# A change to a kernel

A Trainium2 kernel in Tile for eight cores. Each change is traced through the code before it is run; then its result is given, and at the end why.

## The inputs

From the reference program:

~~~python
kernel_name = 'mk_seq_preln_d1_jaxref_r8_7dae99'
_drawn_inputs = setup_float32
def setup_float32(seed: int=0):
    np.random.seed(seed)
    _w = jnp.asarray
    def _L0_attn_setup():
        import jax, jax.numpy as jnp
        import numpy as np
        import math
        DIM_EMB = 128
        DIM_QK = 128
        DIM_V = 128
        NORM_FACT = 1.0 / math.sqrt(DIM_EMB)
        key = jax.random.key(0)
        k0, k1, k2, k3 = jax.random.split(key, 4)
        x = jax.random.normal(k0, (4, 512, DIM_EMB), dtype=jnp.float32)
        s = 1.0 / math.sqrt(DIM_EMB)
        Wq = jax.random.uniform(k1, (DIM_QK, DIM_EMB), jnp.float32, -s, s)
        Wk = jax.random.uniform(k2, (DIM_QK, DIM_EMB), jnp.float32, -s, s)
        Wv = jax.random.uniform(k3, (DIM_V, DIM_EMB), jnp.float32, -s, s)
        return {'x': x, 'Wq': Wq, 'Wk': Wk, 'Wv': Wv}
    _L0_attn_in = _L0_attn_setup()
    def _L0_ffn_setup():
        import jax, jax.numpy as jnp
        import numpy as np
        B, S, D, E = (4, 256, 128, 8)
        H = 2 * D
        key = jax.random.key(0)
        ks = jax.random.split(key, 7)
        s_d = 1.0 / np.sqrt(D)
        s_h = 1.0 / np.sqrt(H)
        return {'x': jax.random.normal(ks[0], (B, S, D), dtype=jnp.float32), 'w_router': jax.random.normal(ks[1], (D, E), dtype=jnp.float32) * s_d, 'b_router': jnp.zeros((E,), dtype=jnp.float32), 'w1': jax.random.normal(ks[2], (E, D, H), dtype=jnp.float32) * s_d, 'b1': jnp.zeros((E, H), dtype=jnp.float32), 'w2': jax.random.normal(ks[3], (E, H, D), dtype=jnp.float32) * s_h, 'b2': jnp.zeros((E, D), dtype=jnp.float32)}
    _L0_ffn_in = _L0_ffn_setup()
    _d = {'L0_attn_x': _L0_attn_in['x'], 'L0_attn_Wq': _L0_attn_in['Wq'], 'L0_attn_Wk': _L0_attn_in['Wk'], 'L0_attn_Wv': _L0_attn_in['Wv'], 'L0_ffn_w_router': _L0_ffn_in['w_router'], 'L0_ffn_b_router': _L0_ffn_in['b_router'], 'L0_ffn_w1': _L0_ffn_in['w1'], 'L0_ffn_b1': _L0_ffn_in['b1'], 'L0_ffn_w2': _L0_ffn_in['w2'], 'L0_ffn_b2': _L0_ffn_in['b2']}
    _x0 = _d['L0_attn_x']
    _d['L0_attn_x'] = jax.random.normal(jax.random.fold_in(jax.random.key(0), 1), (4, 1024, 128), dtype=_x0.dtype)
    del _x0
    return _d
def setup_float32(seed=0):
    import zlib
    import numpy as np
    out = dict(_drawn_inputs(seed))
    spreads = {'L0_ffn_b_router': (0.0, 0.1), 'L0_ffn_b1': (0.0, 0.305), 'L0_ffn_b2': (0.0, 0.1)}
    factors = {}
    for name, (base, spread) in spreads.items():
        noise = np.random.default_rng([zlib.crc32(name.encode()), seed]).standard_normal(out[name].shape)
        drawn = base * np.exp(spread * noise) if base else spread * noise
        out[name] = jnp.asarray(drawn.astype(out[name].dtype))
    for name, factor in factors.items():
        out[name] = (out[name] * factor).astype(out[name].dtype)
    return out
def setup_inputs():
    return {k: jnp.asarray(v).astype(jnp.bfloat16) for k, v in setup_float32(0).items()}
~~~

## The kernel

This version passes the check below.

~~~python
import math
import concourse.bass as bass
from concourse import mybir
from concourse.kernels.custom_comms.operand import get_peer_info
from concourse.libnrt import PhysicalAddress, logical_to_physical_core_id
BF = mybir.dt.bfloat16
F32 = mybir.dt.float32
ACTF = mybir.ActivationFunctionType
ALU = mybir.AluOpType
AX = mybir.AxisListType
EPS = 1e-5
BIG = 1e30
I32 = mybir.dt.int32
PM = (5, 2)
NP = max(PM)
LO = min(PM)
ON_DVE = {(0, 5), (0, 6), (1, 4), (1, 5)}
ENG = (mybir.EngineType.PE, mybir.EngineType.Activation, mybir.EngineType.DVE)
ORDERED = {*ENG, mybir.EngineType.Pool}
NORM2 = 43.0
ON_POOL = {(0, 7), (1, 6), (1, 7)}
R128 = math.sqrt(128.0)
def input_shard_spec():
    return {"L0_attn_x": (("core_a", "core_b"), None, None)}
def kernel(tc, ins, outs):
    nc = tc.nc
    out = outs[0]
    x = ins["L0_attn_x"]
    with (
        tc.sbuf_pool(name="const", bufs=1) as cp,
        tc.sbuf_pool(name="work", bufs=1) as wp,
        tc.psum_pool(name="ps", bufs=1) as pp,
    ):
        def acc(name, dt=F32):
            return pp.tile([128, 512 if dt == F32 else 1024], dt, name=name, tag="acc", bufs=8)
        x_sb = wp.tile([128, 8, 128], BF, name="x_sb")
        xv = x[0].rearrange("(h g p j) d -> h p g (j d)", h=2, g=2, p=128, j=2)
        for h in range(2):
            nc.sync.dma_start(
                out=x_sb[:, 4 * h : 4 * h + 4, :].rearrange("p (g j) d -> p g (j d)", g=2), in_=xv[h])
        nc.scalar.preload_act_table_set("natural_log_exp_and_others")
        wq = cp.tile([128, 128], BF, name="wq")
        wk = cp.tile([128, 128], BF, name="wk")
        wv = cp.tile([128, 128], BF, name="wv")
        nc.scalar.dma_start(out=wq[:], in_=ins["L0_attn_Wq"][:, :])
        nc.scalar.dma_start(out=wk[:], in_=ins["L0_attn_Wk"][:, :])
        nc.scalar.dma_start(out=wv[:], in_=ins["L0_attn_Wv"][:, :])
        w1 = cp.tile([128, 8, 256], BF, name="w1")
        w2 = cp.tile([128, 8, 2, 128], BF, name="w2")
        wr = cp.tile([128, 8], BF, name="wr")
        nc.sync.dma_start(out=w2[:], in_=ins["L0_ffn_w2"].rearrange("e (p c) d -> p e c d", c=2))
        nc.sync.dma_start(out=w1[:], in_=ins["L0_ffn_w1"].rearrange("e d h -> d e h"))
        nc.sync.dma_start(out=wr[:], in_=ins["L0_ffn_w_router"][:, :])
        zz = cp.tile([128, 512], BF, name="zz")
        nc.vector.memset(zz[:], 0.0)
        ones = cp.tile([128, 128], BF, name="ones")
        nc.vector.memset(ones[:], 1.0)
        epsc = cp.tile([128, 1], F32, name="epsc")
        nc.gpsimd.memset(epsc[:], EPS)
        ident = cp.tile([128, 128], BF, name="ident")
        nc.gpsimd.memset(ident[:], 0.0)
        nc.gpsimd.affine_select(
            out=ident[:], in_=ident[:], compare_op=ALU.not_equal, fill=1.0, base=0,
            pattern=[[-1, 128]], channel_multiplier=1,
        )
        def warm(n, name):
            d_ps = acc(name)
            for _ in range(n):
                nc.tensor.matmul(d_ps[:, 0:512], lhsT=zz[:, 0:128], rhs=zz[:], start=True, stop=True)
        b1n = cp.tile([8, 256], BF, name="b1n")
        nc.gpsimd.dma_start(out=b1n[:], in_=ins["L0_ffn_b1"][:, :])
        b2p = cp.tile([128, 128], BF, name="b2p")
        nc.gpsimd.memset(b2p[:], 0.0)
        nc.gpsimd.dma_start(out=b2p[0:8, :], in_=ins["L0_ffn_b2"][:, :])
        brp = cp.tile([128, 8], BF, name="brp")
        nc.gpsimd.memset(brp[:], 0.0)
        nc.gpsimd.dma_start(out=brp[0:1, :], in_=ins["L0_ffn_b_router"][:].unsqueeze(0))
        xown = wp.tile([128, 4, 128], BF, name="xown")
        rev = cp.tile([128, 2, 8], F32, name="rev")
        pv = cp.tile([128, 1], F32, name="pv")
        eye = cp.tile([8, 8], F32, name="eye")
        neg = cp.tile([8, 8], F32, name="neg")
        pen = cp.tile([128, NP, 2, 128], BF, name="pen")
        every = [wp.tile([128, 7, 256], BF, name=f"every{g}") for g in range(2)]
        b1t = cp.tile([128, 2, 8], F32, name="b1t")
        tab = [cp.tile([128, 128], BF, name=f"tab{q}") for q in range(2)]
        tf = [cp.tile([40, 128], F32, name=f"tf{q}") for q in range(2)]
        sel = cp.tile([8, 40], BF, name="sel")
        noth = cp.tile([128, 8, 8], BF, name="noth")
        rb1 = cp.tile([128, 8, 2], BF, name="rb1")
        radj = cp.tile([128, 8 - LO, 2, 40], BF, name="radj")
        for z in (radj, pen, *tab):
            zf = z[:].bitcast(F32)
            nc.vector.memset(zf, 0.0)
        def constants():
            nc.gpsimd.iota(rev[:], pattern=[[0, 2], [-1, 8]], base=8, channel_multiplier=0,
                           allow_small_or_imprecise_dtypes=True)
            nc.gpsimd.memset(pv[:], -1.0)
            for r0 in (0, 32):
                nc.gpsimd.iota(pv[r0 : r0 + 8, :], pattern=[[0, 1]], base=8, channel_multiplier=-1,
                               allow_small_or_imprecise_dtypes=True)
            nc.gpsimd.memset(sel[:], 0.0)
            for r0 in (0, 32):
                nc.gpsimd.tensor_copy(sel[:, r0 : r0 + 8], ident[0:8, 0:8])
            nc.gpsimd.memset(noth[:], -1.0)
            nc.gpsimd.affine_select(out=noth[:], in_=noth[:], compare_op=ALU.not_equal, fill=0.0, base=0,
                                    pattern=[[1, 8], [-1, 8]], channel_multiplier=0)
        def bias_columns():
            b1_ps = acc("b1_ps", BF)
            for c in range(2):
                nc.tensor.transpose(
                    b1_ps[:, c * 8 : c * 8 + 8],
                    b1n[:].rearrange("e (p c) -> e c p", c=2)[:, c, :],
                    ident[0:8, 0:8],
                )
            return b1_ps
        def bias_rest(b1_ps):
            nc.vector.tensor_copy(b1t[:], b1_ps[:, 0:16].rearrange("p (c e) -> p c e", c=2))
            nc.gpsimd.tensor_scalar(out=rb1[:].rearrange("p e c -> p c e"), in0=b1t[:], scalar1=0.0, scalar2=None,
                                    op0=ALU.max)
            for r0 in (0, 32):
                nc.gpsimd.tensor_tensor(
                    out=radj[:, :, :, r0 : r0 + 8],
                    in0=rb1[:, LO:8, :].unsqueeze(3).to_broadcast([128, 8 - LO, 2, 8]),
                    in1=noth[:, LO:8, :].unsqueeze(2).to_broadcast([128, 8 - LO, 2, 8]), op=ALU.mult)
            nc.gpsimd.tensor_copy(eye[:], ident[0:8, 0:8])
            nc.gpsimd.tensor_scalar(out=neg[:], in0=eye[:], scalar1=-1.0, scalar2=BIG, op0=ALU.add, op1=ALU.mult)
            for e in range(NP):
                nc.gpsimd.tensor_scalar(
                    out=pen[0:8, e, :, :], in0=b1n[:].rearrange("e (p c) -> e c p", c=2),
                    scalar1=eye[:, e : e + 1], scalar2=neg[:, e : e + 1], op0=ALU.mult, op1=ALU.add)
        def bias_table(q):
            t_ps = acc(f"t_ps{q}")
            if q == 0:
                nc.tensor.matmul(t_ps[0:40, 0:128], lhsT=sel[:], rhs=b2p[0:8, :], start=True, stop=False)
            es = range(PM[0], 8) if q == 0 else range(PM[1], PM[0])
            for i, (e, c) in enumerate((e, c) for e in es for c in range(2)):
                nc.tensor.matmul(t_ps[0:40, 0:128], lhsT=radj[:, e - LO, c, :], rhs=w2[:, e, c, :],
                                 start=(q == 1 and i == 0), stop=(e == es[-1] and c == 1))
            nc.scalar.copy(tf[q][:], t_ps[0:40, 0:128])
        def split_table(q):
            if q == 1:
                nc.gpsimd.tensor_tensor(out=tf[1][:], in0=tf[1][:], in1=tf[0][:], op=ALU.add)
            nc.gpsimd.tensor_copy(tab[q][0:40, :], tf[q][:])
            nc.gpsimd.tensor_tensor(out=tab[q][32:40, :], in0=tf[q][32:40, :], in1=tab[q][32:40, :], op=ALU.subtract)
        st = wp.tile([128, 8, 3], F32, name="st")
        rs = wp.tile([128, 8], F32, name="rs")
        rl = wp.tile([128, 8], F32, name="rl")
        nm = wp.tile([128, 8], F32, name="nm")
        xh = wp.tile([128, 8, 128], BF, name="xh")
        xt = wp.tile([128, 1024], BF, name="xt")
        a_sb = cp.tile([128, 128], BF, name="a_sb")
        wvt = cp.tile([128, 128], BF, name="wvt")
        gt = wp.tile([128, 512], BF, name="gt")
        def xhat(j, eng):
            if eng is nc.scalar:
                nc.scalar.activation(xh[:, j, :], x_sb[:, j, :], ACTF.Identity,
                                     bias=nm[:, j : j + 1], scale=rs[:, j : j + 1])
            else:
                eng.tensor_scalar(
                    out=xh[:, j, :], in0=x_sb[:, j, :], scalar1=st[:, j, 1:2],
                    scalar2=rs[:, j : j + 1], op0=ALU.subtract, op1=ALU.mult)
        def neg_mean(h):
            hs = slice(4 * h, 4 * h + 4)
            nc.vector.scalar_tensor_tensor(out=nm[:, hs], in0=st[:, hs, 1], scalar=-1.0, in1=rs[:, hs],
                                           op0=ALU.mult, op1=ALU.mult)
        def front():
            half_pe = nc.tensor.partition_id() % 2
            half_g = nc.gpsimd.partition_id() % 2
            warm(6, "warm0")
            for h in range(2):
                hs = slice(4 * h, 4 * h + 4)
                for g in range(2 * h, 2 * h + 2):
                    nc.vector.bn_stats(
                        out=st[:, 2 * g : 2 * g + 2, :].rearrange("p t s -> p (t s)"),
                        in_=x_sb[:, 2 * g : 2 * g + 2, :].rearrange("p t d -> p d t"),
                    )
                nc.scalar.activation(rl[:, hs], st[:, hs, 2], ACTF.Ln, bias=epsc[:], scale=1.0 / 128.0)
                nc.scalar.activation(rs[:, hs], rl[:, hs], ACTF.Exp, scale=-0.5)
            neg_mean(0)
            for j in range(3):
                xhat(j, nc.vector)
            neg_mean(1)
            for j, eng in ((7, nc.gpsimd), (3, nc.scalar), (4, nc.vector), (5, nc.vector), (6, nc.scalar)):
                xhat(j, eng)
            nc.gpsimd.tensor_copy(xown[:], x_sb[:, bass.ds(half_g * 4, 4), :])
            constants()
            a_ps = acc("a_ps")
            nc.tensor.matmul(a_ps[:, 0:128], lhsT=wq[:], rhs=wk[:], start=True, stop=True)
            nc.scalar.copy(a_sb[:], a_ps[:, 0:128])
            xt_ps = [acc(f"xt_ps{h}", BF) for h in range(2)]
            for j in range(8):
                nc.tensor.transpose(xt_ps[j // 4][:, (j % 4) * 128 : (j % 4 + 1) * 128], xh[:, j, :], ident[:])
            wvt_ps = acc("wvt_ps", BF)
            nc.tensor.transpose(wvt_ps[:, 0:128], wv[:], ident[:])
            nc.vector.tensor_copy(xt[:, 0:512], xt_ps[0][:, 0:512])
            nc.vector.tensor_copy(xt[:, 512:1024], xt_ps[1][:, 0:512])
            b1_ps = bias_columns()
            warm(2, "warm1")
            for q, cpy in ((0, nc.scalar.copy), (1, nc.vector.tensor_copy)):
                g_ps = acc(f"g_ps{q}")
                nc.tensor.matmul(g_ps[:, 0:256], lhsT=a_sb[:], rhs=xt[:, bass.ds(half_pe * 512 + q * 256, 256)],
                                 start=True, stop=True)
                cpy(gt[:, 256 * q : 256 * q + 256], g_ps[:, 0:256])
            nc.vector.tensor_scalar(out=wvt[:], in0=wvt_ps[:, 0:128], scalar1=1.0 / R128, scalar2=None, op0=ALU.mult)
            warm(1, "warm2")
            bias_rest(b1_ps)
        va = wp.tile([128, 8, 129], BF, name="va")
        nc.gpsimd.memset(va[:, :, 128:129], 1.0)
        def values(h):
            v_ps = acc(f"v_ps{h}")
            for j in range(4):
                k = 4 * h + j
                nc.tensor.matmul(v_ps[:, j * 128 : (j + 1) * 128], lhsT=xt[:, k * 128 : (k + 1) * 128],
                                 rhs=wvt[:], start=True, stop=True)
            nc.vector.tensor_copy(va[:, 4 * h : 4 * h + 4, 0:128],
                                  v_ps[:].rearrange("p (a b) -> p a b", a=4))
        h1 = wp.tile([128, 4, 128], F32, name="h1")
        rc = wp.tile([128, 4], F32, name="rc")
        st2 = wp.tile([128, 4, 3], F32, name="st2")
        rs2 = wp.tile([128, 4], F32, name="rs2")
        rl2 = wp.tile([128, 4], F32, name="rl2")
        x2 = wp.tile([128, 4, 128], BF, name="x2")
        x2t = wp.tile([128, 512], BF, name="x2t")
        pt = wp.tile([128, 2, 8, 256], BF, name="pt")
        lmx = wp.tile([128, 4], F32, name="lmx")
        dl = wp.tile([128, 4, 8], F32, name="dl")
        sl = wp.tile([128, 4, 8], F32, name="sl")
        ixc = wp.tile([128, 4], BF, name="ixc")
        ex = wp.tile([128, 4, 8], F32, name="ex")
        pr = wp.tile([128, 4], F32, name="pr")
        prs = wp.tile([128, 4], F32, name="prs")
        oht = wp.tile([128, 512], BF, name="oht")
        ixp = {}
        x2m = wp.tile([128, 2, 8, 256], BF, name="x2m")
        hm = wp.tile([128, 2, 8, 2, 256], BF, name="hm")
        fin = [wp.tile([128, 256], BF, name=f"fin{g}") for g in range(2)]
        dg = wp.tile([128, 4, 128], BF, name="dg")
        mx = wp.tile([128, 4, 2], F32, name="mx")
        def true_max():
            for t in range(4):
                for kk in range(2):
                    l_ps = acc(f"l_ps{t}{kk}")
                    nc.tensor.matmul(l_ps[:], lhsT=gt[:, t * 128 : (t + 1) * 128],
                                     rhs=xt[:, kk * 512 : kk * 512 + 512], start=True, stop=True)
                    nc.vector.tensor_reduce(out=mx[:, t, kk : kk + 1], in_=l_ps[:], axis=AX.X, op=ALU.max)
                nc.vector.tensor_tensor(out=mx[:, t, 0:1], in0=mx[:, t, 0:1], in1=mx[:, t, 1:2], op=ALU.max)
                nc.vector.tensor_scalar(out=dg[:, t, :], in0=ident[:], scalar1=mx[:, t, 0:1], scalar2=-1.0,
                                        op0=ALU.mult, op1=ALU.mult)
        def logits(q, kk):
            lt_ps = acc(f"lt_ps{q}{kk}")
            for k2 in range(2):
                k = kk * 2 + k2
                nc.tensor.matmul(lt_ps[:, k2 * 256 : (k2 + 1) * 256], lhsT=xt[:, k * 128 : (k + 1) * 128],
                                 rhs=gt[:, q * 256 : (q + 1) * 256], start=True, stop=True)
            nc.scalar.activation(pt[:, q, 2 * kk : 2 * kk + 2, :].rearrange("p a b -> p (a b)"), lt_ps[:], ACTF.Exp)
        def shifted_logits(k):
            lt_ps = acc(f"ls_ps{k}")
            nc.tensor.matmul(lt_ps[:], lhsT=ones[:], rhs=dg[:].rearrange("p a b -> p (a b)"), start=True, stop=False)
            nc.tensor.matmul(lt_ps[:], lhsT=xt[:, k * 128 : (k + 1) * 128], rhs=gt[:], start=False, stop=True)
            nc.scalar.activation(pt[:, :, k, :], lt_ps[:].rearrange("p (q n) -> p q n", q=2), ACTF.Exp)
        ops = {}
        def slot(d, key, name, again):
            if not again:
                d[key] = acc(name)
            return d[key]
        def mix(t, again, ks=range(8)):
            q, i = t // 2, t % 2
            if ks[0] == 0:
                slot(ops, t, f"o_ps{t}", again and t > 1)
            for k in ks:
                nc.tensor.matmul(ops[t][:, 0:129], lhsT=pt[:, q, k, i * 128 : (i + 1) * 128], rhs=va[:, k, :],
                                 start=(k == 0), stop=(k == 7))
        def inverse(t):
            nc.vector.reciprocal(rc[:, t : t + 1], ops[t][:, 128:129])
        def residual(t):
            nc.vector.scalar_tensor_tensor(
                out=h1[:, t, :], in0=ops[t][:, 0:128], scalar=rc[:, t : t + 1], in1=xown[:, t, :],
                op0=ALU.mult, op1=ALU.add)
        hs = wp.tile([128, 4, 128], F32, name="hs")
        def residual_split(t):
            nc.scalar.activation(hs[:, t, :], ops[t][:, 0:128], ACTF.Copy, scale=rc[:, t : t + 1])
            nc.gpsimd.tensor_tensor(out=h1[:, t, :], in0=hs[:, t, :], in1=xown[:, t, :], op=ALU.add)
        def stats2(q):
            qs = slice(2 * q, 2 * q + 2)
            nc.vector.bn_stats(
                out=st2[:, qs, :].rearrange("p t s -> p (t s)"),
                in_=h1[:, qs, :].rearrange("p t d -> p d t"),
            )
        def xhat2(q):
            x2t_ps = acc(f"x2t_ps{q}", BF)
            for t in range(2 * q, 2 * q + 2):
                nc.vector.tensor_scalar(
                    out=x2[:, t, :], in0=h1[:, t, :], scalar1=st2[:, t, 1:2],
                    scalar2=rs2[:, t : t + 1], op0=ALU.subtract, op1=ALU.mult)
                nc.tensor.transpose(x2t_ps[:, (t - 2 * q) * 128 : (t - 2 * q + 1) * 128], x2[:, t, :], ident[:])
            return x2t_ps
        def evac2(q, x2t_ps):
            nc.vector.tensor_copy(x2t[:, 256 * q : 256 * q + 256], x2t_ps[:, 0:256])
        rps = {}
        def scores(q):
            r_ps = slot(rps, q, f"r_ps{q}", False)
            for t in range(2):
                rr = r_ps[:, t * 8 : t * 8 + 8]
                nc.tensor.matmul(rr, lhsT=x2t[:, q * 256 + t * 128 : q * 256 + (t + 1) * 128], rhs=wr[:],
                                 start=True, stop=False)
                nc.tensor.matmul(rr, lhsT=ones[:], rhs=brp[:], start=False, stop=True)
        def router(q):
            qs = slice(2 * q, 2 * q + 2)
            r_ps = rps[q]
            lg = r_ps[:, 0:16].rearrange("p (a b) -> p a b", a=2)
            nc.vector.tensor_reduce(out=lmx[:, qs], in_=lg, axis=AX.X, op=ALU.max)
            for t in range(2):
                nc.vector.scalar_tensor_tensor(out=sl[:, 2 * q + t, :], in0=lg[:, t, :],
                                               scalar=lmx[:, 2 * q + t : 2 * q + t + 1], in1=rev[:, 0, :],
                                               op0=ALU.is_ge, op1=ALU.mult)
            nc.vector.tensor_reduce(out=ixc[:, qs], in_=sl[:, qs, :], axis=AX.X, op=ALU.max)
            nc.vector.tensor_tensor(out=dl[:, qs, :], in0=lg, in1=lmx[:, qs].unsqueeze(2).to_broadcast([128, 2, 8]),
                                    op=ALU.subtract)
        ixs = wp.tile([128, 2, 256], BF, name="ixs")
        def copy_index(q):
            nc.scalar.copy(ixs[:, q, :], ixp[q][:, 0:256])
        def index(q, again=False):
            ix_ps = slot(ixp, q, f"ix_ps{q}", again)
            for t in range(2):
                nc.tensor.matmul(ix_ps[:, t * 128 : (t + 1) * 128],
                                 lhsT=ixc[:, 2 * q + t : 2 * q + t + 1].to_broadcast([128, 128]), rhs=ident[:],
                                 start=True, stop=True)
        def onehot(q):
            nc.vector.tensor_scalar(out=oht[:, q * 256 : q * 256 + 256], in0=ixp[q][:, 0:256], scalar1=pv[:],
                                    scalar2=None, op0=ALU.is_equal)
        def prob(q):
            qs = slice(2 * q, 2 * q + 2)
            nc.scalar.activation(ex[:, qs, :], dl[:, qs, :], ACTF.Exp)
            nc.vector.tensor_reduce(out=prs[:, qs], in_=ex[:, qs, :], axis=AX.X, op=ALU.add)
            nc.vector.reciprocal(pr[:, qs], prs[:, qs])
        w1v = w1[:].rearrange("p e (h c) -> p e c h", c=2)
        def masked(q, e):
            if (q, e) in ON_POOL:
                m = x2m[:, q, e, :]
                nc.gpsimd.tensor_scalar(out=m, in0=ixs[:, q, :], scalar1=float(8 - e), scalar2=None, op0=ALU.is_equal)
                nc.gpsimd.tensor_tensor(out=m, in0=m, in1=x2t[:, 256 * q : 256 * q + 256], op=ALU.mult)
                return
            nc.vector.scalar_tensor_tensor(
                out=x2m[:, q, e, :], in0=ixp[q][:, 0:256], scalar=float(8 - e),
                in1=x2t[:, 256 * q : 256 * q + 256], op0=ALU.is_equal, op1=ALU.mult)
        def layer1(q, e):
            for c in range(2):
                if c == 0 or (q, e) == (1, 7):
                    hps[q, e, c] = acc(f"h_ps{q}{e}{c}")
                else:
                    hps[q, e, c] = hps[q, e, 0]
                nc.tensor.matmul(hps[q, e, c][:, c * 256 : c * 256 + 256], lhsT=w1v[:, e, c, :], rhs=x2m[:, q, e, :],
                                 start=True, stop=True)
        def relu1(q, e):
            for c in range(2):
                hc = hps[q, e, c][:, c * 256 : c * 256 + 256]
                if (q, e) in ON_DVE or (q, e, c) == (1, 7, 1):
                    nc.vector.tensor_scalar(out=hm[:, q, e, c, :], in0=hc, scalar1=b1t[:, c, e : e + 1], scalar2=0.0,
                                            op0=ALU.add, op1=ALU.max)
                else:
                    nc.scalar.activation(hm[:, q, e, c, :], hc, ACTF.Relu, bias=b1t[:, c, e : e + 1])
        hps = {}
        def open1(q, e, again=False):
            hp = slot(hps, (q, e), f"h_ps{q}{e}", again)
            for c in range(2):
                nc.tensor.matmul(hp[:, c * 256 : c * 256 + 256], lhsT=w1v[:, e, c, :],
                                 rhs=x2t[:, 256 * q : 256 * q + 256], start=(c == 0), stop=False)
        def close1(q, e):
            hp = hps[q, e]
            for c in range(2):
                nc.tensor.matmul(hp[:, c * 256 : c * 256 + 256], lhsT=pen[:, e, c, :],
                                 rhs=oht[:, 256 * q : 256 * q + 256], start=False, stop=(c == 1))
            ho = hm[:, q, e, :, :].rearrange("p c n -> p (c n)")
            if (q, e) in ON_DVE:
                nc.vector.tensor_scalar(out=ho, in0=hp[:], scalar1=0.0, scalar2=None, op0=ALU.max)
            else:
                nc.scalar.activation(ho, hp[:], ACTF.Relu)
        yp = {}
        def layer2(q, e, last=False, ts=None):
            for t in range(2) if ts is None else ts:
                if (q, t) not in yp:
                    yp[q, t] = acc(f"y_ps{q}{t}") if q or not t else yp[q, 0]
                yt = yp[q, t][:, t * 128 : t * 128 + 128]
                own = q == 1
                for c in range(2):
                    nc.tensor.matmul(yt, lhsT=hm[:, q, e, c, t * 128 : (t + 1) * 128], rhs=w2[:, e, c, :],
                                     start=(e == 0 and c == 0 and (own or t == 0)),
                                     stop=(last and c == 1 and (own or t == 1)))
        def lookup(q):
            for t in range(2):
                nc.tensor.matmul(yp[q, t][:, t * 128 : t * 128 + 128],
                                 lhsT=oht[:, q * 256 + t * 128 : q * 256 + (t + 1) * 128], rhs=tab[q][:],
                                 start=False, stop=False)
        def finish(q):
            for t in range(2):
                nc.vector.scalar_tensor_tensor(
                    out=fin[q][:, t * 128 : t * 128 + 128], in0=yp[q, t][:, t * 128 : t * 128 + 128],
                    scalar=pr[:, 2 * q + t : 2 * q + t + 1], in1=h1[:, 2 * q + t, :], op0=ALU.mult, op1=ALU.add)
        sq = wp.tile([128, 512], BF, name="sq")
        inr = wp.tile([128, 4], BF, name="inr")
        flag = wp.tile([128, 1], I32, name="flag")
        def squares():
            nc.vector.tensor_tensor(out=sq[:], in0=gt[:], in1=gt[:], op=ALU.mult)
        def norms():
            n_ps = acc("n_ps")
            for t in range(4):
                nc.tensor.matmul(n_ps[:, t : t + 1], lhsT=sq[:, t * 128 : (t + 1) * 128], rhs=ones[:, 0:1],
                                 start=True, stop=True)
            nc.vector.tensor_scalar(out=inr[:], in0=n_ps[:, 0:4], scalar1=NORM2, scalar2=None, op0=ALU.is_le)
        def verdict():
            c_ps = acc("c_ps")
            nc.tensor.matmul(c_ps[:, 0:4], lhsT=ones[:], rhs=inr[:], start=True, stop=True)
            with nc.allow_low_precision("integers up to 512"):
                nc.vector.tensor_reduce(out=flag[:], in_=c_ps[:, 0:4], axis=AX.X, op=ALU.add)
        def stats2_act(q):
            qs = slice(2 * q, 2 * q + 2)
            nc.scalar.activation(rl2[:, qs], st2[:, qs, 2], ACTF.Ln, bias=epsc[:], scale=1.0 / 128.0)
            nc.scalar.activation(rs2[:, qs], rl2[:, qs], ACTF.Exp, scale=-0.5)
        def attend(again):
            if again:
                true_max()
                for k in range(8):
                    shifted_logits(k)
            else:
                front()
                squares()
                logits(0, 0)
                logits(0, 1)
                values(0)
                logits(0, 2)
                norms()
                values(1)
                logits(0, 3)
                logits(1, 0)
                logits(1, 1)
                verdict()
                mix(0, again, range(4))
                mix(1, again, range(4))
            for t in range(2):
                mix(t, again, range(0 if again else 4, 8))
            for t in range(2):
                inverse(t)
            for t in range(2):
                residual(t)
            if not again:
                logits(1, 2)
                logits(1, 3)
            stats2(0)
            for k in range(0, 8, 2):
                mix(2, again, range(k, k + 2))
                mix(3, again, range(k, k + 2))
            good = None if again else nc.values_load(flag[0:1, 0:1], engines=ENG, min_val=0, max_val=512)
            stats2_act(0)
            return good
        def experts():
            xa = xhat2(0)
            inverse(2)
            inverse(3)
            residual_split(2)
            residual_split(3)
            nc.gpsimd.memset(every[0][:], 0.0)
            evac2(0, xa)
            bias_table(0)
            scores(0)
            for e in range(4):
                open1(0, e)
            router(0)
            index(0)
            open1(0, 4)
            split_table(0)
            stats2(1)
            stats2_act(1)
            onehot(0)
            masked(0, 5)
            copy_index(0)
            bias_table(1)
            masked(0, 7)
            close1(0, 0)
            close1(0, 1)
            xa = xhat2(1)
            layer1(0, 5)
            close1(0, 2)
            masked(0, 6)
            evac2(1, xa)
            close1(0, 3)
            relu1(0, 5)
            scores(1)
            layer2(0, 0)
            close1(0, 4)
            layer1(0, 6)
            split_table(1)
            nc.gpsimd.memset(every[1][:], 0.0)
            router(1)
            layer2(0, 1)
            index(1)
            open1(1, 0)
            lookup(0)
            layer2(0, 2)
            onehot(1)
            masked(1, 2)
            copy_index(1)
            masked(1, 7)
            masked(1, 6)
            layer1(0, 7)
            relu1(0, 6)
            relu1(0, 7)
            open1(1, 1)
            layer2(0, 5)
            layer2(0, 3)
            close1(1, 0)
            masked(1, 3)
            layer1(1, 2)
            relu1(1, 2)
            layer2(0, 4)
            close1(1, 1)
            masked(1, 4)
            layer1(1, 3)
            relu1(1, 3)
            layer2(0, 6)
            masked(1, 5)
            prob(0)
            layer2(0, 7, True)
            layer1(1, 4)
            relu1(1, 4)
            finish(0)
            layer1(1, 5)
            relu1(1, 5)
            layer2(1, 0)
            lookup(1)
            layer1(1, 6)
            relu1(1, 6)
            layer2(1, 1)
            layer1(1, 7)
            relu1(1, 7)
            prob(1)
            for e in range(2, 7):
                layer2(1, e)
            for t in range(2):
                layer2(1, 7, True, (t,))
            finish(1)
        with tc.manual_schedule(engines=ORDERED):
            good = attend(False)
            with tc.If(good < 512):
                attend(True)
            experts()
        ov = out.rearrange("b s d -> (b s d)").rearrange("(r g p f) -> g p r f", r=8, g=2, p=128)
        with tc.collective(replica_groups=[list(range(8))], shared_outs=[e[:] for e in every], sems=2) as cc:
            for arm in tc.SwitchCoreId([mybir.EngineType.Pool], n=128):
                rank = arm.logical % 8
                base = arm.logical - rank
                pas = [PhysicalAddress.from_phys(logical_to_physical_core_id(base + r, arm.node_id_4),
                                                 node_id=arm.node_id_4) for r in range(8)]
                for g in range(2):
                    if rank:
                        peer = get_peer_info(pas[rank], pas[0])
                        cc.remote_dma(every[g][:, rank - 1, :], fin[g][:], remote_sem=cc.sems[g],
                                      pid=peer.peer_pid, routing_id=peer.peer_routing_id, dma_engine_mask=peer.peer_dma_mask)
                    else:
                        if g == 0:
                            cc.wait_entry_barrier(synchronizes=[e[:] for e in every])
                        inc = sum(bin(get_peer_info(pas[r], pas[0]).peer_dma_mask).count("1")
                                  for r in range(1, 8))
                        cc.wait_inc(cc.sems[g], inc, acquire=[every[g][:]])
        with tc.manual_schedule(engines={mybir.EngineType.SP}):
            nc.sync.dma_start(out=ov[0][:, 0, :], in_=fin[0][:])
            nc.sync.dma_start(out=ov[0][:, 1:8, :], in_=every[0][:])
            nc.sync.dma_start(out=ov[1][:, 0, :], in_=fin[1][:])
            nc.sync.dma_start(out=ov[1][:, 1:8, :], in_=every[1][:])
~~~

## The check

Each version is built for the chip and then run in the instruction-level simulator with its race detector on. The run must end, and the outputs must be finite and agree with the reference within bounds. A version can fail by a data race, a semaphore race, a deadlock, NaN or inf, wrong values, a read of memory that it has not written, or a refusal by the build. The simulator fills memory that was never written with NaN and refuses most reads of bytes that still belong to an earlier tile. Tile gives a tile its slot at its first write; tiles of one tag take their slots in the order in which the code first writes them, while other ready work may be reordered; a deadlock over slots is found when the kernel is built.

## Change 1, to the kernel above

~~~diff
--- before.py
+++ after.py
@@ -18,7 +18,7 @@
 ENG = (mybir.EngineType.PE, mybir.EngineType.Activation, mybir.EngineType.DVE)
 ORDERED = {*ENG, mybir.EngineType.Pool}
 NORM2 = 43.0
-ON_POOL = {(0, 7), (1, 6), (1, 7)}
+ON_POOL = {(0, 7), (1, 7)}
 R128 = math.sqrt(128.0)
 def input_shard_spec():
     return {"L0_attn_x": (("core_a", "core_b"), None, None)}
@@ -137,6 +137,8 @@
             for i, (e, c) in enumerate((e, c) for e in es for c in range(2)):
                 nc.tensor.matmul(t_ps[0:40, 0:128], lhsT=radj[:, e - LO, c, :], rhs=w2[:, e, c, :],
                                  start=(q == 1 and i == 0), stop=(e == es[-1] and c == 1))
+            return t_ps
+        def copy_table(q, t_ps):
             nc.scalar.copy(tf[q][:], t_ps[0:40, 0:128])
         def split_table(q):
             if q == 1:
@@ -446,10 +448,14 @@
             if not again:
                 logits(1, 2)
                 logits(1, 3)
+                t_ps = bias_table(0)
+                nc.gpsimd.memset(every[0][:], 0.0)
             stats2(0)
             for k in range(0, 8, 2):
                 mix(2, again, range(k, k + 2))
                 mix(3, again, range(k, k + 2))
+            if not again:
+                nc.vector.tensor_copy(tf[0][:], t_ps[0:40, 0:128])
             good = None if again else nc.values_load(flag[0:1, 0:1], engines=ENG, min_val=0, max_val=512)
             stats2_act(0)
             return good
@@ -459,22 +465,21 @@
             inverse(3)
             residual_split(2)
             residual_split(3)
-            nc.gpsimd.memset(every[0][:], 0.0)
+            split_table(0)
+            nc.gpsimd.memset(every[1][:], 0.0)
+            copy_table(1, bias_table(1))
             evac2(0, xa)
-            bias_table(0)
             scores(0)
             for e in range(4):
                 open1(0, e)
             router(0)
             index(0)
             open1(0, 4)
-            split_table(0)
             stats2(1)
             stats2_act(1)
             onehot(0)
             masked(0, 5)
             copy_index(0)
-            bias_table(1)
             masked(0, 7)
             close1(0, 0)
             close1(0, 1)
@@ -490,7 +495,7 @@
             close1(0, 4)
             layer1(0, 6)
             split_table(1)
-            nc.gpsimd.memset(every[1][:], 0.0)
+            prob(0)
             router(1)
             layer2(0, 1)
             index(1)
@@ -501,7 +506,6 @@
             masked(1, 2)
             copy_index(1)
             masked(1, 7)
-            masked(1, 6)
             layer1(0, 7)
             relu1(0, 6)
             relu1(0, 7)
@@ -519,11 +523,11 @@
             relu1(1, 3)
             layer2(0, 6)
             masked(1, 5)
-            prob(0)
+            masked(1, 6)
             layer2(0, 7, True)
             layer1(1, 4)
+            finish(0)
             relu1(1, 4)
-            finish(0)
             layer1(1, 5)
             relu1(1, 5)
             layer2(1, 0)
~~~

### Trace

1. Hunks in order.
   - `ON_POOL` loses (1,6), so `masked(1,6)` becomes one DVE op reading `ixp[1]` in PSUM.
   - `bias_table` returns `t_ps` (tag "acc"), and `copy_table` holds the ACT copy to `tf`.
   - `attend(False)` gains `bias_table(0)`, the Pool memset of `every[0]`, and a DVE copy of `t_ps[0:40, 0:128]` into `tf[0]`.
   - `experts` runs `split_table(0)`, the `every[1]` memset and table 1 early, and drops the old calls.
   - `prob(0)` moves ahead of `router(1)`, `masked(1,6)` goes after `masked(1,5)`, and `finish(0)` goes before `relu1(1,4)`.

2. Are the operands of the early `bias_table(0)` written by then? It reads `sel` (Pool, `constants()`), `b2p` (Pool memset, then DMA), `radj` and `w2`. `radj` is zeroed on DVE near the top. Its columns 0:8 and 32:40 are written by Pool in `bias_rest`, the last call of `front()`. All of these precede the new call, under the same names. With PM=(5,2), e runs 5,6,7 and `e - LO` is 3,4,5, inside 6.

3. Accumulation in `t_ps0`: the `sel` matmul has start=True, followed by six matmuls without it. The last, (7,1), has stop=True. The tile owns its bank, so the `mix` starts clear other banks. The Trainium skill's PSUM page says `first_mm` clears only the bank and quadrants it writes. Partitions 0:40 are written by every matmul and read by the copy.

4. Is the new copy legal? It is a DVE fp32 [40,128] copy from PSUM to SBUF, which VectorE may do. `tf[0]` is [40,128] F32. Its first reader is `split_table(0)` on Pool, which touches only SBUF. That call now stands in `experts`, after the copy in code order.

5. The If. `good` is loaded on PE, ACT and DVE only. Does the guarded body gain a Pool instruction? Both additions stand under `if not again:`, so `attend(True)` still uses only PE, DVE and ACT. `t_ps` is bound and used only in the first call. Its copy precedes `values_load`, so no reader of that tile lies beyond the branch.

6. Slots, eight in "acc". Before the new call, `o_ps0` and `o_ps1` end at `residual`, and the `lt_ps` tiles end at their Exp. Then `t_ps0`, `o_ps2` and `o_ps3` make 3 live. The DVE copy leaves 2. PE does not need that copy in order to run `mix`, so no cycle arises. In `attend(True)` the `o_ps2` and `o_ps3` tiles are reused, and the rest are transient or `o_ps0`/`o_ps1`.

7. Slots in `experts`:
   - `x2t_ps0` makes 3. `residual_split` ends the two o tiles, leaving 1. `t_ps1` makes 2, and `copy_table` with `evac2` leaves 0.
   - `r_ps0` plus four `open1` tiles make 5. `router(0)` leaves 4, `ix_ps0` makes 5, and `open1(0,4)` makes 6.
   - Two closes leave 4. `x2t_ps1` and layer1(0,5) make 6, falling to 1 (`h_ps04`) at `relu1(0,5)`.
   - Afterwards `r_ps1` and `y_ps00` make 3. From `index(1)` to layer1(0,7) the peak is 5: `y_ps00`, `h_ps06`, `ix_ps1`, `h_ps10`, `h_ps07`.
   The old position of table 1 would have made 7, so the pressure falls.

8. Later `masked(1,6)`: `ix_ps1` already lived until `masked(1,5)`, and no tile is allocated between the two calls. The op takes one PSUM input and one SBUF input, within the one-PSUM-tensor limit for VectorE. `x2m[:,1,6,:]` is read only by `layer1(1,6)`, further down. The last Pool entry for half 1, (1,7), still reads `ixs` after `copy_index(1)`.

9. Does early `prob(0)` make engines wait in a ring? ACT does its Exp after the relu of `close1(0,4)`. That relu needs PE matmuls already issued before this point in code order. The DVE reduce then waits on that Exp. `dl` for half 0 was written in `router(0)`. `pr` is read only in `finish(0)`, later. Every producer stands above its consumer and the four compute engines follow code order, so no cycle forms.

10. `finish(0)` before `relu1(1,4)`, both on DVE: it waits for `layer2(0,7,True)`, which precedes `layer1(1,4)` on PE and does not need that relu. `h_ps14` merely stays live a little longer, and no tile is allocated between the swapped lines.

11. Table values: `split_table(1)` adds `tf[0]` to `tf[1]`. Pool has only read `tf[0]`, and ACT wrote `tf[1]` for e=2,3,4. `tab[0]` is ready well before `lookup(0)`, and `tab[1]` before `lookup(1)`. Both `every` tiles get their memset on Pool ahead of the collective.

12. Nothing found fails. The riskiest new access is the DVE read of `t_ps0` with its `tf[0]` handover to Pool across the If. It closes by standing before `values_load`, while `split_table(0)` stands after the branch under tracked dependencies. The forecast is a pass.

Verdict before the run: it passes the check (chance of passing: 90 in 100).

### Result

The version passed the check.

## Why change 1 passed

A near version deadlocked:

~~~text
concourse.bass_interp.DeadlockException: Deadlock detected!
Tile l_ps00_400 (needed by I-399, BassTileConditionalBlock from kernel.py::549) is waiting for a slot of tag 'acc' of pool 'ps' (bufs=8); only 3 of that tag's slots are held (by o_ps2_367, o_ps3_370, t_ps0_357), but this control-flow block can't start until as many are free as its body uses.
If the tiles on a line above must be live at the same time, raise bufs= for their tag or give some of them another tag.
Core 0, ins I-506, InstTensorScalarPtr from kernel.py::295 deadlocked waiting for instruction I-484, InstTensorScalarPtr from kernel.py::279 to complete in instruction I-506
[cut]
~~~

From that version to this one:

~~~diff
--- before.py
+++ after.py
@@ -420,5 +420,4 @@
             nc.scalar.activation(rl2[:, qs], st2[:, qs, 2], ACTF.Ln, bias=epsc[:], scale=1.0 / 128.0)
             nc.scalar.activation(rs2[:, qs], rl2[:, qs], ACTF.Exp, scale=-0.5)
-        tps = []
         def attend(again):
             if again:
@@ -450,5 +449,5 @@
                 logits(1, 2)
                 logits(1, 3)
-                tps.append(bias_table(0))
+                t_ps = bias_table(0)
                 nc.gpsimd.memset(every[0][:], 0.0)
             stats2(0)
@@ -456,4 +455,6 @@
                 mix(2, again, range(k, k + 2))
                 mix(3, again, range(k, k + 2))
+            if not again:
+                nc.vector.tensor_copy(tf[0][:], t_ps[0:40, 0:128])
             good = None if again else nc.values_load(flag[0:1, 0:1], engines=ENG, min_val=0, max_val=512)
             stats2_act(0)
@@ -465,9 +466,7 @@
             residual_split(2)
             residual_split(3)
-            copy_table(0, tps[0])
             split_table(0)
             nc.gpsimd.memset(every[1][:], 0.0)
-            tps.append(bias_table(1))
-            copy_table(1, tps[1])
+            copy_table(1, bias_table(1))
             evac2(0, xa)
             scores(0)
~~~

The place most likely to break is the "acc" pool at `with tc.If(good < 512):`. `t_ps0` is filled before the branch, and `o_ps2` and `o_ps3` must live through it because `mix` reuses them for `again and t > 1`.

The near version read `t_ps0` only through `copy_table(0, tps[0])` in `experts()`, after the branch. Its message shows three held slots, `o_ps2_367, o_ps3_370, t_ps0_357`, and a conditional block that cannot start until as many slots are free as its body uses. That rule comes from the message. Five of eight were free; `t_ps0` could be released only by a copy placed after the block, so nothing could give way.

This version places `nc.vector.tensor_copy(tf[0][:], t_ps[0:40, 0:128])` before `values_load`. Its last reader then stands ahead of the branch, two slots stay held and six can be free. The body of `attend(True)` is the same in both versions, so five being too few and six enough implies a need of six; that figure is inferred, not printed. The message's I-506 waiting for I-484 is likely a consequence of the blocked block.

The deadlock is found at build, so the near version gives no program. The simulator pass settles nothing about the chip.

The trace in hindsight. The forecast was right. Step 5 decided it: "no reader of that tile lies beyond the branch"; step 12 named the same copy as the riskiest place. The live counts in steps 6 and 7 recount correctly, including peaks of 3, 6 and 5.

What the trace lacked is the reason the position matters. Step 6 argued only that PE does not need the copy and called the body's tiles transient; it never set the body's demand against slots held across the If. Step 12 closed on tracked dependencies rather than slots. The pass settles the doubts about the early `prob(0)`, the moved `finish(0)` and the DVE form of `masked(1,6)` for this checker.

To carry over. When a change first writes a PSUM tile before a Tile `If`, check that its last reader also stands before the branch, and count the slots held across the branch against what the body needs free.
